# A change to a kernel

A Trainium2 kernel in Tile for eight cores. Each change is traced through the code before it is run; then its result is given, and at the end why.

## The inputs

From the reference program:

~~~python
kernel_name = 'mk_vit_tower_d1_tok_img512_r4_0a3ec5'
~~~

The reference program's inputs, by name, type and shape, before any split over the cores:

~~~text
x: bfloat16 [64, 3, 224, 224]
L0_tok_w: bfloat16 [128, 768]
L0_tok_b: bfloat16 [128]
L0_attn_Wq: bfloat16 [512, 128]
L0_attn_Wkv: bfloat16 [1024, 128]
L0_attn_Wo: bfloat16 [128, 512]
L0_ffn_router_w: bfloat16 [11, 128]
L0_ffn_W1: bfloat16 [6, 128, 341]
L0_ffn_b1: bfloat16 [6, 341]
L0_ffn_W2: bfloat16 [6, 341, 128]
L0_ffn_b2: bfloat16 [6, 128]
~~~

## The kernel

This version passes the check below.

~~~python
from contextlib import ExitStack
import concourse.bass as bass
import concourse.tile as tile
from concourse import mybir
from concourse.replica_groups import PhysicalAddress, get_dma_mask_from_physical, logical_to_physical_core_id
BF = mybir.dt.bfloat16
F32 = mybir.dt.float32
I32 = mybir.dt.int32
ET = mybir.EngineType
U32 = mybir.dt.uint32
AF = mybir.ActivationFunctionType
OP = mybir.AluOpType
AX = mybir.AxisListType
PARTS = [(6,), (5, 1), (4, 2), (4, 1, 1), (3, 3), (3, 2, 1), (3, 1, 1, 1), (2, 2, 2),
         (2, 2, 1, 1), (2, 1, 1, 1, 1), (1, 1, 1, 1, 1, 1)]
GROUP = [list(range(8))]
def input_shard_spec():
    return {"x": (None, None, "core_a", "core_b")}
def kernel(tc, ins, outs):
    nc = tc.nc
    ins = {k: v[:] for k, v in ins.items()}
    x = ins["x"]
    out = outs[0][:]
    es = ExitStack()
    def bc(ap, dim, n):
        shp = list(ap.shape)
        shp[dim] = n
        return ap.broadcast_to(shp)
    def after(inst, gate):
        tc.add_manual_dep(inst.ins, gate.ins.name,
                          mybir.DependencyInfo(mybir.DependencyClass.NoSync, mybir.DependencyReason.DATA),
                          reason="one table load")
    with es:
        con = es.enter_context(tc.sbuf_pool(name="con", bufs=1))
        wk = es.enter_context(tc.sbuf_pool(name="wk", bufs=2))
        big = es.enter_context(tc.psum_pool(name="big", bufs=3))
        sm = es.enter_context(tc.psum_pool(name="sm", bufs=2))
        pid = nc.sync.partition_id()
        hb = pid % 2
        xs = con.tile([128, 2, 64, 112], BF, name="xs")
        nc.scalar.preload_act_table_set("natural_log_exp_and_others")
        wt = con.tile([128, 1024], BF, name="wt")
        nc.scalar.dma_start(out=wt[:, 0:768], in_=ins["L0_tok_w"])
        def load(c, hf, s, r, w0, w1, d0):
            p0 = hf * 64 + c * 16
            nc.sync.dma_start(out=xs[p0:p0 + 16, s, :, d0:d0 + w1 - w0],
                              in_=x[:, c, bass.ds(hb * 64 + r * 16, 16), w0:w1].rearrange("b h w -> h b w"))
        for c in range(3):
            load(c, 0, 0, 0, 0, 64, 0)
            load(c, 0, 1, 1, 0, 64, 0)
        bt = con.tile([128, 128], BF, name="bt")
        nc.scalar.dma_start(out=bt[:], in_=bc(ins["L0_tok_b"].unsqueeze(0), 0, 128))
        wq = con.tile([128, 4, 128], BF, name="wq")
        nc.sync.dma_start(out=wq[:], in_=ins["L0_attn_Wq"].rearrange("(p c) d -> p c d", c=4))
        wkv = con.tile([128, 8, 128], BF, name="wkv")
        nc.sync.dma_start(out=wkv[:], in_=ins["L0_attn_Wkv"].rearrange("(p c) d -> p c d", c=8))
        wo = con.tile([128, 512], BF, name="wo")
        nc.sync.dma_start(out=wo[:], in_=ins["L0_attn_Wo"])
        for c in range(3):
            p0 = 64 + c * 16
            load(c, 1, 0, 2, 0, 64, 0)
            nc.sync.dma_start(out=xs[p0:p0 + 16, 1, :, 0:16],
                              in_=x[:, c, 48:64, 48:64].rearrange("b h w -> h b w"))
            nc.sync.dma_start(out=xs[p0:p0 + 16, 1, :, 16:64],
                              in_=x[:, c, 48:64, bass.ds(hb * 64, 48)].rearrange("b h w -> h b w"))
        for c in range(3):
            load(c, 0, 0, 0, 64, 112, 64)
            load(c, 0, 1, 1, 64, 112, 64)
            load(c, 1, 0, 2, 64, 96, 64)
            load(c, 1, 1, 2, 96, 112, 64)
        rw = con.tile([16, 128], BF, name="rw")
        nc.sync.dma_start(out=rw[0:11], in_=ins["L0_ffn_router_w"])
        w1s, w2s, b1s = [], [], []
        SLOT = {0: [(0, 0)], 1: [(0, 1)], 2: [(0, 2), (1, 3)], 3: [(1, 4)], 4: [(1, 5)],
                5: [(1, 6), (2, 7)], 6: [(2, 8)], 7: [(2, 9)]}
        for g in range(2):
            b1r = con.tile([8, 128], BF, name=f"b1r_{g}")
            fb = ins["L0_ffn_b1"][3 * g:3 * g + 3].rearrange("e f -> (e f)")
            nc.vector.memset(b1r[:], 0.0)
            nc.sync.dma_start(out=b1r[0:7], in_=fb[0:896].rearrange("(t p) -> t p", p=128))
            nc.sync.dma_start(out=b1r[7:8, 0:127], in_=fb[896:1023].unsqueeze(0))
            b1s.append(b1r)
        b2b = con.tile([128, 6, 128], BF, name="b2b")
        for g in range(2):
            w1 = con.tile([128, 1024], BF, name=f"w1_{g}")
            nc.vector.memset(w1[:, 1023:1024], 0.0)
            nc.sync.dma_start(out=w1[:, 0:1023].rearrange("p (e f) -> p e f", e=3),
                              in_=ins["L0_ffn_W1"][3 * g:3 * g + 3].rearrange("e d f -> d e f"))
            w2 = con.tile([128, 10, 128], BF, name=f"w2_{g}")
            nc.vector.memset(w2[:, 2:4], 0.0)
            nc.vector.memset(w2[:, 6:8], 0.0)
            nc.vector.memset(w2[:, 9], 0.0)
            f2 = ins["L0_ffn_W2"][3 * g:3 * g + 3].rearrange("e f d -> (e f) d")
            nc.sync.dma_start(out=w2[:, 0:2], in_=f2[0:256].rearrange("(t p) d -> p t d", p=128))
            nc.sync.dma_start(out=w2[0:85, 2], in_=f2[256:341])
            nc.sync.dma_start(out=w2[85:128, 3], in_=f2[341:384])
            nc.sync.dma_start(out=w2[:, 4:6], in_=f2[384:640].rearrange("(t p) d -> p t d", p=128))
            nc.sync.dma_start(out=w2[0:42, 6], in_=f2[640:682])
            nc.sync.dma_start(out=w2[42:128, 7], in_=f2[682:768])
            nc.sync.dma_start(out=w2[:, 8], in_=f2[768:896])
            nc.sync.dma_start(out=w2[0:127, 9], in_=f2[896:1023])
            if g == 0:
                nc.sync.dma_start(out=b2b[:], in_=bc(ins["L0_ffn_b2"].unsqueeze(0), 0, 128))
            w1s.append(w1)
            w2s.append(w2)
        ident = con.tile([128, 128], BF, name="ident")
        nc.gpsimd.memset(ident[:], 0.0)
        nc.gpsimd.affine_select(out=ident[:], in_=ident[:], pattern=[[-1, 128]], compare_op=OP.not_equal,
                                fill=1.0, base=0, channel_multiplier=1)
        nc.vector.memset(wt[:, 768:1024], 0.0)
        mask = con.tile([128, 2, 64], BF, name="mask")
        nc.gpsimd.memset(mask[:], 0.0)
        for tr in range(2):
            sg = 1 if tr else -1
            for X in range(2):
                v = mask[X * 64:X * 64 + 64, tr]
                nc.gpsimd.affine_select(out=v, in_=v, pattern=[[sg, 64]], compare_op=OP.is_ge,
                                        fill=-8.0e6, base=0, channel_multiplier=-sg)
        sel = con.tile([128, 8, 64], BF, name="sel")
        for X in range(2):
            nc.vector.tensor_copy(
                out=sel[X * 64:X * 64 + 64],
                in_=bc(ident[X * 64:X * 64 + 64, X * 64:X * 64 + 8].unsqueeze(2), 2, 64))
        pw = con.tile([128, 11, 6], F32, name="pw")
        nc.vector.memset(pw[:], 0.0)
        for i, p in enumerate(PARTS):
            j = 0
            while j < len(p):
                k = j
                while k < len(p) and p[k] == p[j]:
                    k += 1
                nc.vector.memset(pw[:, i, j:k], p[j] / 6.0)
                j = k
        iota = con.tile([128, 11], F32, name="iota")
        nc.gpsimd.iota(iota[:], pattern=[[1, 11]], base=0, channel_multiplier=0,
                       allow_small_or_imprecise_dtypes=True)
        onesb = con.tile([128, 1], BF, name="onesb")
        nc.vector.memset(onesb[:], 1.0)
        one0 = con.tile([128, 128], BF, name="one0")
        nc.vector.memset(one0[:], 0.0)
        nc.vector.memset(one0[0:1], 1.0)
        epsb = con.tile([128, 1], F32, name="epsb")
        nc.vector.memset(epsb[:], 1e-5)
        mpads = []
        for i in range(2):
            mp = con.tile([128, 128], BF, name=f"mpad{i}")
            nc.vector.memset(mp[:], 0.0)
            mpads.append(mp)
        h2 = con.tile([128, 16, 128], F32, name="h2")
        y2T = con.tile([128, 2048], BF, name="y2T")
        nc.gpsimd.memset(h2[:, 13:16], 0.0)
        nc.gpsimd.memset(h2[64:128, 12], 0.0)
        nc.gpsimd.memset(y2T[:, 1600:2048], 0.0)
        vs = con.tile([128, 13, 8, 65], BF, name="vs")
        nc.vector.memset(vs[:, :, :, 64:65], 1.0)
        wtT = con.tile([128, 16, 128], BF, name="wtT")
        pt = big.tile([128, 2048], BF, name="pt", tag="big")
        for pwi in range(16):
            ap = wt[:].rearrange("p (c h w) -> p (c h) w", c=4, h=16)[:, :, pwi]
            for hf in range(2):
                nc.tensor.transpose(pt[hf * 64:hf * 64 + 64, pwi * 128:(pwi + 1) * 128], ap, ident[:])
        warm = big.tile([128, 1024], F32, name="warm", tag="big")
        for i in range(8):
            nc.tensor.matmul(warm[:, (i % 2) * 512:(i % 2) * 512 + 512], lhsT=ident[:], rhs=wt[:, 0:512],
                             start=True, stop=True)
        wtTf = wtT[:].rearrange("p a b -> p (a b)")
        nc.vector.tensor_copy(out=wtTf[:, 0:1024], in_=pt[:, 0:1024])
        nc.scalar.copy(out=wtTf[:, 1024:2048], in_=pt[:, 1024:2048])
        qkvT = con.tile([128, 12, 128], BF, name="qkvT")
        woT = con.tile([128, 4, 128], BF, name="woT")
        rwT = con.tile([128, 2, 16], BF, name="rwT")
        b1T = con.tile([128, 2, 8], F32, name="b1T")
        def prep_qkv():
            pt2 = big.tile([128, 2048], BF, name="pt2", tag="big")
            for c in range(12):
                nc.tensor.transpose(pt2[:, c * 128:(c + 1) * 128], wq[:, c] if c < 4 else wkv[:, c - 4], ident[:])
            q2 = qkvT[:].rearrange("p a b -> p (a b)")
            src_q = pt2[:, 0:512].rearrange("d (c p) -> d c p", c=4)
            src_kv = pt2[:, 512:1536].rearrange("d (c p) -> d c p", c=8)
            nc.vector.tensor_copy(out=q2[:, 0:512].rearrange("d (p c) -> d c p", c=4), in_=src_q)
            nc.scalar.copy(out=q2[:, 512:1024].rearrange("d (p c) -> d c p", c=8), in_=src_kv[:, :, 0:64])
            nc.vector.tensor_copy(out=q2[:, 1024:1536].rearrange("d (p c) -> d c p", c=8), in_=src_kv[:, :, 64:128])
        def prep_wo():
            pt3 = sm.tile([128, 1024], BF, name="pt3", tag="sm")
            for c in range(4):
                nc.tensor.transpose(pt3[:, c * 128:(c + 1) * 128], wo[:, c * 128:(c + 1) * 128], ident[:])
            nc.vector.tensor_copy(out=woT[:].rearrange("p a b -> p (a b)"), in_=pt3[:, 0:512])
        def prep_small():
            pt4 = sm.tile([128, 1024], BF, name="pt4", tag="sm")
            nc.tensor.transpose(pt4[:, 0:11], rw[0:11, :], ident[0:11, 0:11])
            for g in range(2):
                nc.tensor.transpose(pt4[:, 16 + 8 * g:24 + 8 * g], b1s[g][:], ident[0:8, 0:8])
            nc.vector.tensor_copy(out=rwT[:, 0, 0:11], in_=pt4[:, 0:11])
            nc.vector.tensor_scalar(out=rwT[:, 1, 0:11], in0=pt4[:, 0:11], scalar1=0.5, scalar2=None, op0=OP.mult)
            nc.vector.tensor_copy(out=b1T[:].rearrange("p a b -> p (a b)"), in_=pt4[:, 16:32])
        hs = con.tile([128, 13, 128], F32, name="hs")
        yT = con.tile([128, 1664], BF, name="yT")
        qT = con.tile([128, 4, 1600], BF, name="qT")
        kT = con.tile([128, 4, 1600], BF, name="kT")
        chunks = [(0, 4), (4, 8), (8, 12), (12, 13)]
        ach = [(2 * g, min(2 * g + 2, 13)) for g in range(7)]
        def npart(pos):
            return 64 if pos == 12 else 128
        gates = []
        def ln_a(src, p0, p1, nm, dve=False, pool=False):
            n = p1 - p0
            P = npart(p0)
            st = wk.tile([128, 4, 6], F32, name="st" + nm)
            mv = wk.tile([128, 4, 2], F32, name="mv" + nm)
            for i in range(n):
                nc.vector.bn_stats(out=st[0:P, i], in_=src[0:P, p0 + i])
                nc.vector.bn_aggr(out=mv[0:P, i], in_=st[0:P, i])
            rs = wk.tile([128, 4], F32, name="rs" + nm)
            if dve:
                v = wk.tile([128, 4], F32, name="lnv")
                vh = wk.tile([128, 4], F32, name="lnvh")
                t = wk.tile([128, 4], F32, name="lnt")
                it = wk.tile([128, 4], I32, name="lni")
                y0 = wk.tile([128, 4], I32, name="lny")
                nc.vector.tensor_scalar(out=v[0:P, 0:n], in0=mv[0:P, 0:n, 1], scalar1=1e-5, scalar2=None, op0=OP.add)
                nc.vector.tensor_scalar(out=it[0:P, 0:n], in0=v[0:P, 0:n].bitcast(I32), scalar1=1, scalar2=None,
                                        op0=OP.logical_shift_right)
                nc.vector.tensor_scalar(out=vh[0:P, 0:n], in0=v[0:P, 0:n], scalar1=-0.5, scalar2=None, op0=OP.mult)
                nc.vector.tensor_scalar(out=y0[0:P, 0:n], in0=it[0:P, 0:n], scalar1=-1.0, scalar2=float(0x5f3759df),
                                        op0=OP.mult, op1=OP.add)
                y = y0[0:P, 0:n].bitcast(F32)
                for _ in range(2):
                    nc.vector.tensor_tensor(out=t[0:P, 0:n], in0=vh[0:P, 0:n], in1=y, op=OP.mult)
                    nc.vector.tensor_tensor(out=t[0:P, 0:n], in0=t[0:P, 0:n], in1=y, op=OP.mult)
                    nc.vector.scalar_tensor_tensor(out=rs[0:P, 0:n], in0=t[0:P, 0:n], scalar=1.5, in1=y,
                                                   op0=OP.add, op1=OP.mult)
                    y = rs[0:P, 0:n]
            else:
              nc.scalar.activation(rs[0:P, 0:n], mv[0:P, 0:n, 1], AF.Ln, bias=epsb[0:P])
              gates.append(nc.scalar.activation(rs[0:P, 0:n], rs[0:P, 0:n], AF.Exp, scale=-0.5))
            nb = wk.tile([128, 4], F32, name="nb" + nm)
            nc.vector.scalar_tensor_tensor(out=nb[0:P, 0:n], in0=mv[0:P, 0:n, 0], scalar=-1.0, in1=rs[0:P, 0:n],
                                           op0=OP.mult, op1=OP.mult)
            ybs = []
            for i in range(n):
                yb = wk.tile([128, 128], BF, name="yb" + nm, bufs=8)
                ybs.append(yb)
                if i % 2 == 0 or dve:
                    (nc.gpsimd if pool else nc.vector).tensor_scalar(out=yb[0:P], in0=src[0:P, p0 + i], scalar1=mv[0:P, i, 0:1],
                                            scalar2=rs[0:P, i:i + 1], op0=OP.subtract, op1=OP.mult)
                else:
                    nc.scalar.activation(yb[0:P], src[0:P, p0 + i], AF.Identity, scale=rs[0:P, i:i + 1],
                                         bias=nb[0:P, i:i + 1])
            return ybs
        def ln_b(ybs, dstT, p0, p1, dve=False):
            n = p1 - p0
            P = npart(p0)
            ps = sm.tile([128, 512], BF, name="lnps", tag="sm")
            for i in range(n):
                nc.tensor.transpose(ps[:, i * 128:i * 128 + P], ybs[i][0:P], ident[0:P, 0:P])
            w = n * 128 if P == 128 else 64
            (nc.vector.tensor_copy if dve else nc.scalar.copy)(out=dstT[:, p0 * 128:p0 * 128 + w], in_=ps[:, 0:w])
        def tok_lhs(pos, pwi):
            hf = HF[pos]
            xv = xs[hf * 64:hf * 64 + 48]
            if pos == 12:
                return xv[:, 0, :, 80 + pwi]
            col = (0, 1, 2, 3, 0, 1, 2, 3, 4, 5, 6, 4)[pos]
            return xv.rearrange("p s b w -> p (s b) w")[:, :, col * 16 + pwi]
        HF = (0, 0, 0, 0, 1, 1, 1, 1, 0, 0, 0, 1, 1)
        def estep(*poss):
            AB = big.tile([128, 2, 512], F32, name="emb", tag="big")
            for pwi in range(16):
                for pos in poss:
                    hf = HF[pos]
                    nc.tensor.matmul(AB[0:npart(pos), hf, 0:128], lhsT=tok_lhs(pos, pwi),
                                     rhs=wtT[hf * 64:hf * 64 + 48, pwi], start=(pwi == 0), stop=(pwi == 15))
            for pos in poss:
                P = npart(pos)
                nc.vector.tensor_tensor(out=hs[0:P, pos], in0=AB[0:P, HF[pos], 0:128], in1=bt[0:P], op=OP.add)
        def qk_mm(ci, split=False):
            p0, p1 = ach[ci]
            c0 = p0 * 128
            w = 64 if p0 == 12 else 256
            for dst, b0 in ((qT, 0), (kT, 4)):
                ps = big.tile([128, 4, 256], F32, name="qkps", tag="big")
                for j in range(4):
                    nc.tensor.matmul(ps[:, j, 0:w], lhsT=qkvT[:, b0 + j], rhs=yT[:, c0:c0 + w], start=True, stop=True)
                if split:
                    nc.scalar.copy(out=dst[:, 0:2, c0:c0 + w], in_=ps[:, 0:2, 0:w])
                    nc.vector.tensor_copy(out=dst[:, 2:4, c0:c0 + w], in_=ps[:, 2:4, 0:w])
                else:
                    nc.scalar.copy(out=dst[:, :, c0:c0 + w], in_=ps[:, :, 0:w])
        def v_mm(ci):
            p0, p1 = ach[ci]
            for pos in range(p0, p1):
                P = npart(pos)
                ps = sm.tile([128, 512], F32, name="vps", tag="sm")
                nc.tensor.matmul(ps[0:P], lhsT=yT[:, pos * 128:pos * 128 + P],
                                 rhs=qkvT[:, 8:12].rearrange("p a b -> p (a b)"), start=True, stop=True)
                eng = nc.vector.tensor_copy if pos % 2 == 0 else nc.scalar.copy
                eng(out=vs[0:P, pos, :, 0:64], in_=ps[0:P].rearrange("p (h d) -> p h d", h=8))
        def attention(gi):
            poss = [2 * gi, 2 * gi + 1] if gi < 6 else [12]
            nt = len(poss)
            Xs = [0, 1] if gi < 6 else [0]
            P = 64 * len(Xs)
            def masks(dst, tr, gate=None):
                for pi in range(2):
                    for X in Xs:
                        mm = nc.tensor.matmul(dst[X * 64:X * 64 + 64, pi, 0:nt].rearrange("p a b c -> p (a b) c"),
                                              lhsT=ident[pi * 64:pi * 64 + 64, pi * 64:pi * 64 + 64],
                                              rhs=bc(mask[pi * 64:pi * 64 + 64, tr].unsqueeze(1), 1, nt * 4),
                                              start=True, stop=False)
                        if gate is not None:
                            after(mm, gate)
            def prod(dst, a, b, fin):
                for ti, pos in enumerate(poss):
                    for c in range(4):
                        for X in Xs:
                            for pi in range(2):
                                cols = slice(pos * 128 + X * 64, pos * 128 + X * 64 + 64)
                                nc.tensor.matmul(dst[X * 64:X * 64 + 64, pi, ti, c],
                                                 lhsT=a[pi * 64:pi * 64 + 64, c, cols],
                                                 rhs=b[pi * 64:pi * 64 + 64, c, cols], start=False,
                                                 stop=(fin and ti == nt - 1 and c == 3))
            S = big.tile([128, 2, 2, 4, 64], F32, name="S", tag="big")
            masks(S, 0)
            prod(S, qT, kT, True)
            mp = mpads[gi % 2]
            nc.vector.tensor_reduce(out=mp[0:P].rearrange("p (a b) -> p a b", a=2)[:, :, 0:nt * 4],
                                    in_=S[0:P, :, 0:nt].rearrange("p a b c d -> p a (b c) d"),
                                    axis=AX.X, op=OP.max, negate=True)
            yield
            mps = sm.tile([128, 128], BF, name="mps", tag="sm")
            nc.tensor.transpose(mps[:, 0:P], mp[0:P], ident[0:P, 0:P])
            mT = wk.tile([128, 128], BF, name="mT")
            cp = nc.vector.tensor_copy(out=mT[:, 0:P], in_=mps[:, 0:P])
            yield
            ST = big.tile([128, 2, 2, 4, 64], F32, name="ST", tag="big")
            masks(ST, 1, cp)
            prod(ST, kT, qT, False)
            for ti, pos in enumerate(poss):
                for c in range(4):
                    for X in Xs:
                        for pi in range(2):
                            nc.tensor.matmul(ST[X * 64:X * 64 + 64, pi, ti, c],
                                             lhsT=sel[pi * 64:pi * 64 + 64, ti * 4 + c],
                                             rhs=mT[pi * 64:pi * 64 + 64, X * 64:X * 64 + 64],
                                             start=False, stop=(ti == nt - 1 and c == 3))
            PT = wk.tile([128, 2, 2, 4, 64], BF, name="PT")
            gates.append(nc.scalar.activation(PT[0:P, :, 0:nt].rearrange("p a b c d -> p a (b c) d"),
                                              ST[0:P, :, 0:nt].rearrange("p a b c d -> p a (b c) d"),
                                              AF.Exp, scale=0.125))
            yield
            ons = []
            for ti, pos in enumerate(poss):
                O = big.tile([128, 2, 512], F32, name="O", tag="big")
                def pv(X, pi):
                    for c in range(4):
                        yield (O[X * 64:X * 64 + 64, pi, c * 65:c * 65 + 65], PT[X * 64:X * 64 + 64, pi, ti, c],
                               vs[X * 64:X * 64 + 64, pos, 2 * c + pi])
                seq = []
                if len(Xs) == 2:
                    for a, b in zip(pv(0, 0), pv(1, 1)):
                        seq += [a, b]
                    for a, b in zip(pv(1, 0), pv(0, 1)):
                        seq += [a, b]
                else:
                    seq = list(pv(0, 0)) + list(pv(0, 1))
                for o_, l_, r_ in seq:
                    nc.tensor.matmul(o_, lhsT=l_, rhs=r_, start=True, stop=True)
                Ov = O[0:P, :, 0:260].rearrange("p a (c e) -> p a c e", e=65)
                rz = wk.tile([128, 2, 4], F32, name="rz")
                nc.vector.reciprocal(out=rz[0:P], in_=Ov[:, :, :, 64])
                on = wk.tile([128, 4, 2, 64], BF, name="on", bufs=4)
                nc.vector.tensor_tensor(out=on[0:P].rearrange("p c a d -> p a c d"), in0=Ov[:, :, :, 0:64],
                                        in1=bc(rz[0:P].unsqueeze(3), 3, 64), op=OP.mult)
                ons.append(on)
            yield
            oTs = []
            for ti, pos in enumerate(poss):
                ops = sm.tile([128, 512], BF, name="ops", tag="sm")
                for c in range(4):
                    nc.tensor.transpose(ops[:, c * 128:c * 128 + P], ons[ti][0:P, c].rearrange("p a d -> p (a d)"),
                                        ident[0:P, 0:P])
                oT = wk.tile([128, 4, 128], BF, name="oT", bufs=4)
                (nc.vector.tensor_copy if gi == 5 else nc.scalar.copy)(
                    out=oT[:, :, 0:P], in_=ops[:].rearrange("p (c t) -> p c t", c=4)[:, :, 0:P])
                oTs.append(oT)
            yield
            at = sm.tile([128, 2, 128], F32, name="at", tag="sm")
            for ti, pos in enumerate(poss):
                for c in range(4):
                    nc.tensor.matmul(at[0:P, ti], lhsT=oTs[ti][:, c, 0:P], rhs=woT[:, c],
                                     start=(c == 0), stop=(c == 3))
            nc.vector.tensor_tensor(out=h2[0:P, poss[0]:poss[0] + nt], in0=at[0:P, 0:nt],
                                    in1=hs[0:P, poss[0]:poss[0] + nt], op=OP.add)
            yield
        lg4 = con.tile([128, 4, 16], F32, name="lg4")
        nc.vector.memset(lg4[:], 0.0)
        def logits(ci):
            p0, p1 = chunks[ci]
            lgp = sm.tile([128, 16], F32, name="lgp", tag="sm")
            items = [(pos, X) for pos in range(p0, p1) for X in range(npart(pos) // 64)]
            for n, (pos, X) in enumerate(items):
                shared = pos == 4 and X == 1
                c0 = pos * 128 + X * 64
                for dup in range(2):
                    nc.tensor.matmul(lgp[dup * 64:dup * 64 + 64, 0:11], lhsT=y2T[:, c0:c0 + 64],
                                     rhs=rwT[:, 1 if shared else 0, 0:11], start=(n == 0), stop=(n == len(items) - 1))
            nc.vector.tensor_copy(out=lg4[:, ci, 0:11], in_=lgp[:, 0:11])
        gen, yb1, yb2 = {}, {}, {}
        def st(g):
            if g not in gen:
                gen[g] = attention(g)
            next(gen[g])
        def la(ci):
            yb1[ci] = ln_a(hs, *ach[ci], "a", pool=ci >= 3)
        def lb(ci):
            ln_b(yb1[ci], yT, *ach[ci])
        def l2a(ci):
            yb2[ci] = ln_a(h2, *chunks[ci], "b", ci == 2, ci != 2)
        def l2b(ci):
            ln_b(yb2[ci], y2T, *chunks[ci], ci == 2)
        ob = con.tile([128, 13, 128], BF, name="ob")
        def f1(g, ci, f2_):
            p0, p1 = chunks[ci]
            c0 = p0 * 128
            w = 64 if p0 == 12 else (p1 - p0) * 128
            ps = big.tile([128, 2, 512], F32, name="f1ps", tag="big")
            for j in range(2):
                f = f2_ * 2 + j
                nc.tensor.matmul(ps[:, j, 0:w], lhsT=w1s[g][:, f * 128:(f + 1) * 128], rhs=y2T[:, c0:c0 + w],
                                 start=True, stop=True)
            for j in range(2):
                f = f2_ * 2 + j
                nc.scalar.activation(gts[g][f][:, c0:c0 + w], ps[:, j, 0:w], AF.Gelu, bias=b1T[:, g, f:f + 1])
        def f2_mm(g, ci, e, ps, first=True, last=True):
            p0, p1 = chunks[ci]
            P = npart(p0)
            nc.tensor.matmul(ps, lhsT=one0[:, 0:P], rhs=bc(b2b[:, 3 * g + e].unsqueeze(1), 1, p1 - p0),
                             start=first, stop=False)
            ks = [(f, s) for f in range(8) for (ee, s) in SLOT[f] if ee == e]
            for i in range(p1 - p0):
                for n_, (f, s) in enumerate(ks):
                    nc.tensor.matmul(ps[:, i], lhsT=gts[g][f][:, (p0 + i) * 128:(p0 + i) * 128 + P],
                                     rhs=w2s[g][:, s], start=False,
                                     stop=(last and i == p1 - p0 - 1 and n_ == len(ks) - 1))
        SL = ((0, 1, 2, 3), (7, 8, 9, 10), (4, 5, 6, 11), (12,))
        def f2_ev(g, ci, e, ps, last=False):
            p0, p1 = chunks[ci]
            P = npart(p0)
            for i0, i1 in (((0, 3), (3, 4)) if last and ci == 2 else ((0, p1 - p0),)):
                dst = ob[0:P, SL[ci][i0]:SL[ci][i0] + i1 - i0] if last else h2[0:P, p0 + i0:p0 + i1]
                nc.vector.scalar_tensor_tensor(
                    out=dst, in0=ps[:, i0:i1], scalar=we[0:P, 3 * g + e:3 * g + e + 1], in1=h2[0:P, p0 + i0:p0 + i1],
                    op0=OP.mult, op1=OP.add)
        def bank_sm():
            t = sm.tile([128, 4, 128], F32, name="f2ps", tag="sm")
            return t[:]
        def bank_big():
            t = big.tile([128, 2, 4, 128], F32, name="f2pb", tag="big")
            return t[:, 0], t[:, 1]
        def f2_small(g):
            ps = bank_sm()[0:64]
            for e in range(3):
                f2_mm(g, 3, e, ps[:, e:e + 1], e == 0, e == 2)
            for e in range(3):
                f2_ev(g, 3, e, ps[:, e:e + 1], e == 2)
        gtt = con.tile([128, 8, 1600], BF, name="gtt")
        gts = [[gtt[:, f] for f in range(8)], [qT[:, f] for f in range(4)] + [kT[:, f] for f in range(4)]]
        we = con.tile([128, 6], F32, name="we")
        with tc.manual_schedule(engines={ET.PE}):
            estep(0)
            estep(1)
            la(0)
            prep_qkv()
            estep(2, 4)
            lb(0)
            qk_mm(0, True)
            estep(3, 5)
            st(0)
            la(1)
            v_mm(0)
            prep_wo()
            st(0)
            la(2)
            lb(1)
            st(0)
            qk_mm(1)
            st(1)
            estep(6, 8)
            st(0)
            estep(7, 9)
            v_mm(1)
            lb(2)
            la(3)
            st(1)
            qk_mm(2)
            st(1)
            st(0)
            st(2)
            st(0)
            estep(12)
            st(1)
            v_mm(2)
            lb(3)
            la(6)
            st(2)
            qk_mm(3)
            st(2)
            st(1)
            st(3)
            st(1)
            l2a(0)
            estep(10, 11)
            st(2)
            v_mm(3)
            lb(6)
            la(4)
            st(3)
            qk_mm(6)
            st(3)
            st(2)
            st(6)
            st(2)
            lb(4)
            st(3)
            v_mm(6)
            la(5)
            st(6)
            qk_mm(4)
            st(6)
            st(3)
            st(4)
            st(3)
            l2a(1)
            lb(5)
            st(6)
            v_mm(4)
            l2b(0)
            st(4)
            qk_mm(5)
            st(4)
            st(6)
            st(5)
            st(6)
            l2a(3)
            prep_small()
            logits(0)
            st(4)
            v_mm(5)
            l2b(1)
            st(5)
            st(5)
            st(4)
        with tc.manual_schedule(engines={ET.PE, ET.Activation}):
            pre = nc.scalar.preload_act_table_set("gelu_and_others")
            for gt_ in gates:
                after(pre, gt_)
            f1(0, 0, 0)
            st(4)
            st(5)
            logits(1)
            f1(0, 0, 1)
            st(5)
            l2b(3)
            f1(0, 0, 2)
            st(5)
            l2a(2)
            logits(3)
            f1(0, 0, 3)
            f1(0, 1, 0)
            f1(0, 1, 1)
            f1(0, 1, 2)
            l2b(2)
            f1(0, 1, 3)
            logits(2)
            for k in range(4):
                f1(0, 3, k)
            lg = con.tile([128, 16], F32, name="lg")
            nc.vector.tensor_reduce(out=lg[:], in_=lg4[:].rearrange("p c f -> p f c"), axis=AX.X, op=OP.add)
            lga = con.tile([128, 8, 16], F32, name="lga")
            with tc.collective(replica_groups=GROUP, shared_outs=[lga[:]], sems=1) as cc:
                (recv,) = cc.sems
                inc = cc.remote_dma_broadcast_einops(lga[:], lg[:], remote_sem=recv, repeat="R p f -> S p R f")
                cc.wait_inc(recv, inc, acquire=[lga[:]])
            ls = con.tile([128, 16], F32, name="ls")
            nc.vector.tensor_reduce(out=ls[:], in_=lga[:].rearrange("p r f -> p f r"), axis=AX.X, op=OP.add)
            m8 = con.tile([128, 8], F32, name="m8")
            i8 = con.tile([128, 8], U32, name="i8")
            nc.vector.max(out=m8[:], in_=ls[:, 0:11])
            nc.vector.max_index(out=i8[:], in_max=m8[:], in_values=ls[:, 0:11])
            i8f = con.tile([128, 8], F32, name="i8f")
            nc.vector.tensor_copy(out=i8f[:], in_=i8[:])
            dl = con.tile([128, 1], F32, name="dl")
            nc.vector.tensor_tensor(out=dl[:], in0=m8[:, 0:1], in1=m8[:, 1:2], op=OP.subtract)
            th = con.tile([128, 1], F32, name="th")
            nc.scalar.activation(th[:], dl[:], AF.Tanh, scale=0.5 / 196.0)
            q0 = [bank_sm(), bank_sm()]
            f2_mm(0, 0, 0, q0[0])
            f1(0, 2, 0)
            f2_mm(0, 0, 1, q0[1])
            f1(0, 2, 1)
            q0.append(None)
            q0[2], q10 = bank_big()
            f2_mm(0, 0, 2, q0[2])
            f1(0, 2, 2)
            f2_mm(0, 1, 0, q10)
            f1(0, 2, 3)
            w12 = con.tile([128, 2], F32, name="w12")
            nc.vector.tensor_scalar(out=w12[:, 0:1], in0=th[:], scalar1=0.5, scalar2=0.5, op0=OP.mult, op1=OP.add)
            nc.vector.tensor_scalar(out=w12[:, 1:2], in0=th[:], scalar1=-0.5, scalar2=0.5, op0=OP.mult, op1=OP.add)
            oh = con.tile([128, 2, 11], F32, name="oh")
            for k in range(2):
                nc.vector.tensor_scalar(out=oh[:, k], in0=iota[:], scalar1=i8f[:, k:k + 1], scalar2=w12[:, k:k + 1],
                                        op0=OP.is_equal, op1=OP.mult)
            sw = con.tile([128, 11], F32, name="sw")
            nc.vector.tensor_tensor(out=sw[:], in0=oh[:, 0], in1=oh[:, 1], op=OP.add)
            we6 = con.tile([128, 6, 11], F32, name="we6")
            nc.vector.tensor_tensor(out=we6[:], in0=pw[:].rearrange("p a e -> p e a"),
                                    in1=bc(sw[:].unsqueeze(1), 1, 6), op=OP.mult)
            nc.vector.tensor_reduce(out=we[:], in_=we6[:], axis=AX.X, op=OP.add)
            nc.vector.scalar_tensor_tensor(out=we[:], in0=we[:], scalar=1e-6, in1=we[:], op0=OP.is_gt, op1=OP.mult)
            any_ = con.tile([128, 1], BF, name="any_")
            nc.vector.tensor_reduce(out=any_[:], in_=we[:, 3:6], axis=AX.X, op=OP.max)
            nps = sm.tile([128, 16], F32, name="nps", tag="sm")
            nc.tensor.matmul(nps[0:1, 0:1], lhsT=any_[:], rhs=onesb[:], start=True, stop=True)
            need_i = con.tile([1, 1], I32, name="need_i")
            nc.vector.tensor_scalar(out=need_i[:], in0=nps[0:1, 0:1], scalar1=0.0, scalar2=None, op0=OP.is_gt)
            for e in range(3):
                f2_ev(0, 0, e, q0[e])
            f2_ev(0, 1, 0, q10)
            need = nc.values_load(need_i[0:1, 0:1], min_val=0, max_val=1)
            with tc.If(need != 0, preferred_fallthrough_block=True):
                with tc.For_i(0, 4, 1) as ci:
                    for k in range(4):
                        ps = big.tile([128, 2, 512], F32, name="r1ps", tag="big")
                        for j in range(2):
                            f = 2 * k + j
                            nc.tensor.matmul(ps[:, j], lhsT=w1s[1][:, f * 128:(f + 1) * 128],
                                             rhs=y2T[:, bass.ds(ci * 512, 512)], start=True, stop=True)
                        for j in range(2):
                            f = 2 * k + j
                            nc.scalar.activation(gts[1][f][:, 0:512], ps[:, j], AF.Gelu, bias=b1T[:, 1, f:f + 1])
                    bk = [*bank_big(), bank_sm()]
                    for e in range(3):
                        f2_mm(1, 0, e, bk[e])
                        hv = h2[:, bass.ds(ci * 4, 4)]
                        nc.vector.scalar_tensor_tensor(out=hv, in0=bk[e], scalar=we[:, 3 + e:4 + e], in1=hv,
                                                       op0=OP.mult, op1=OP.add)
        img = [con.tile([128, 8, 2, n, 128], BF, name=f"img{n}") for n in (4, 3)]
        def even(a, h, k):
            return a * 4 + 2 * h + k
        def pieces(stage, r):
            a, q, h = r // 4, (r // 2) % 2, r % 2
            lo, hi = ob[0:64], ob[64:128]
            up, dn = img[stage][0:64, :, q], img[stage][64:128, :, q]
            if stage == 0:
                out_ = [(up[:, even(a, h, 0), 0:4], lo[:, 0:4]),
                        (dn[:, a * 3 + 2 * h, 0:4], hi[:, 0:4]),
                        (up[:, even(a, h, 1), 0:4], lo[:, 7:11])]
                if h == 0:
                    out_ += [(dn[:, a * 3 + 1, 0:3], hi[:, 8:11]), (dn[:, a * 3 + 1, 3:4], hi[:, 7:8])]
                return out_
            out_ = [(up[:, even(a, h, 0), 0:3], lo[:, 4:7]),
                    (dn[:, a * 3 + 2 * h, 0:3], hi[:, 4:7]),
                    (up[:, even(a, h, 1), 0:2], lo[:, 11:13]),
                    (up[:, even(a, h, 1), 2:3], hi[:, 11:12])]
            if h == 1:
                out_.insert(0, (dn[:, a * 3 + 1, 0:3], hi[:, 8:11]))
            return out_
        def send(cc, stage):
            for arm in tc.SwitchCoreId([ET.Pool]):
                me = arm.logical % 8
                def phys(r):
                    return logical_to_physical_core_id(arm.logical - me + r, arm.node_id_4)
                pa = PhysicalAddress.from_phys(phys(0), node_id=arm.node_id_4)
                for dst, src in pieces(stage, me):
                    cc.remote_dma(dst.rearrange("p n d -> p (n d)"), src.rearrange("p n d -> p (n d)"),
                                  remote_sem=cc.sems[stage], pid=pa.pnc, routing_id=pa.rid,
                                  dma_engine_mask=get_dma_mask_from_physical(phys(me), phys(0)))
                if me == 0:
                    total = sum(len(pieces(stage, r)) * bin(get_dma_mask_from_physical(phys(r), phys(0))).count("1")
                                for r in range(8))
                    cc.wait_inc(cc.sems[stage], total, acquire=[img[stage][:]])
        def stores(stage):
            v = out.rearrange("b (a hh q w) d -> b a hh q (w d)", a=2, hh=7, q=2)
            w0, w1 = ((0, 512), (512, 896))[stage]
            for arm in tc.SwitchCoreId([ET.SP, ET.Activation]):
                if arm.logical % 8 == 0:
                    for par in range(2):
                        n = 4 - par
                        for a in range(2):
                            for q in range(2):
                                src = img[stage][par * 64:par * 64 + 64, a * n:a * n + n, q]
                                (nc.sync, nc.scalar)[q].dma_start(out=v[:, a, par::2, q, w0:w1],
                                                                  in_=src.rearrange("p h w d -> p h (w d)"))
        with tc.collective(replica_groups=GROUP, shared_outs=[img[0][:], img[1][:]], sems=2) as cc:
            with tc.manual_schedule(engines={ET.PE}):
                nc.vector.tensor_copy(out=ob[:, 0:4], in_=h2[:, 0:4])
                q1 = bank_big()
                for e in (1, 2):
                    f2_mm(0, 1, e, q1[e - 1])
                    f2_ev(0, 1, e, q1[e - 1], e == 2)
                send(cc, 0)
                stores(0)
                f2_small(0)
                q2 = [*bank_big(), bank_sm()]
                for e in range(3):
                    f2_mm(0, 2, e, q2[e])
                    f2_ev(0, 2, e, q2[e], e == 2)
            send(cc, 1)
            stores(1)
~~~

## The check

Each version is built for the chip and then run in the instruction-level simulator with its race detector on. The run must end, and the outputs must be finite and agree with the reference within bounds. A version can fail by a data race, a semaphore race, a deadlock, NaN or inf, wrong values, a read of memory that it has not written, or a refusal by the build. The simulator fills memory that was never written with NaN and refuses most reads of bytes that still belong to an earlier tile. Tile gives a tile its slot at its first write; tiles of one tag take their slots in the order in which the code first writes them, while other ready work may be reordered; a deadlock over slots is found when the kernel is built.

## Change 1, to the kernel above

~~~diff
--- before.py
+++ after.py
@@ -431,16 +431,17 @@
             for j in range(2):
                 f = f2_ * 2 + j
                 nc.scalar.activation(gts[g][f][:, c0:c0 + w], ps[:, j, 0:w], AF.Gelu, bias=b1T[:, g, f:f + 1])
-        def f2_mm(g, ci, e, ps, first=True, last=True):
+        def f2_mm(g, ci, e, ps, first=True, last=True, bias=False):
             p0, p1 = chunks[ci]
             P = npart(p0)
-            nc.tensor.matmul(ps, lhsT=one0[:, 0:P], rhs=bc(b2b[:, 3 * g + e].unsqueeze(1), 1, p1 - p0),
-                             start=first, stop=False)
+            if bias:
+                nc.tensor.matmul(ps, lhsT=one0[:, 0:P], rhs=bc(b2b[:, 3 * g + e].unsqueeze(1), 1, p1 - p0),
+                                 start=True, stop=False)
             ks = [(f, s) for f in range(8) for (ee, s) in SLOT[f] if ee == e]
             for i in range(p1 - p0):
                 for n_, (f, s) in enumerate(ks):
                     nc.tensor.matmul(ps[:, i], lhsT=gts[g][f][:, (p0 + i) * 128:(p0 + i) * 128 + P],
-                                     rhs=w2s[g][:, s], start=False,
+                                     rhs=w2s[g][:, s], start=(first and not bias and i == 0 and n_ == 0),
                                      stop=(last and i == p1 - p0 - 1 and n_ == len(ks) - 1))
         SL = ((0, 1, 2, 3), (7, 8, 9, 10), (4, 5, 6, 11), (12,))
         def f2_ev(g, ci, e, ps, last=False):
@@ -471,72 +472,72 @@
             estep(1)
             la(0)
             prep_qkv()
-            estep(2, 4)
             lb(0)
             qk_mm(0, True)
+            prep_wo()
+            estep(2, 4)
+            st(0)
             estep(3, 5)
+            la(1)
+            la(2)
             st(0)
-            la(1)
             v_mm(0)
-            prep_wo()
             st(0)
-            la(2)
             lb(1)
+            qk_mm(1, True)
+            estep(6, 8)
+            st(1)
             st(0)
-            qk_mm(1)
+            v_mm(1)
+            lb(2)
+            qk_mm(2)
             st(1)
-            estep(6, 8)
+            st(1)
             st(0)
             estep(7, 9)
-            v_mm(1)
-            lb(2)
             la(3)
-            st(1)
-            qk_mm(2)
-            st(1)
-            st(0)
             st(2)
             st(0)
-            estep(12)
             st(1)
             v_mm(2)
             lb(3)
-            la(6)
+            qk_mm(3)
             st(2)
-            qk_mm(3)
             st(2)
             st(1)
             st(3)
+            estep(12)
+            la(6)
             st(1)
             l2a(0)
-            estep(10, 11)
             st(2)
+            la(4)
             v_mm(3)
             lb(6)
-            la(4)
+            qk_mm(6)
             st(3)
-            qk_mm(6)
             st(3)
             st(2)
             st(6)
+            estep(10, 11)
+            la(5)
             st(2)
-            lb(4)
             st(3)
             v_mm(6)
-            la(5)
+            lb(4)
+            qk_mm(4)
             st(6)
-            qk_mm(4)
             st(6)
             st(3)
             st(4)
             st(3)
             l2a(1)
-            lb(5)
             st(6)
             v_mm(4)
             l2b(0)
+            lb(5)
+            qk_mm(5)
             st(4)
-            qk_mm(5)
             st(4)
             st(6)
             st(5)
@@ -568,10 +569,13 @@
             f1(0, 0, 3)
             f1(0, 1, 0)
             f1(0, 1, 1)
+            qa = bank_big()
+            f2_mm(0, 0, 0, qa[0])
             f1(0, 1, 2)
+            f2_mm(0, 0, 1, qa[1])
             l2b(2)
+            logits(2)
             f1(0, 1, 3)
-            logits(2)
             for k in range(4):
                 f1(0, 3, k)
             lg = con.tile([128, 16], F32, name="lg")
@@ -593,17 +597,10 @@
             nc.vector.tensor_tensor(out=dl[:], in0=m8[:, 0:1], in1=m8[:, 1:2], op=OP.subtract)
             th = con.tile([128, 1], F32, name="th")
             nc.scalar.activation(th[:], dl[:], AF.Tanh, scale=0.5 / 196.0)
-            q0 = [bank_sm(), bank_sm()]
-            f2_mm(0, 0, 0, q0[0])
             f1(0, 2, 0)
-            f2_mm(0, 0, 1, q0[1])
             f1(0, 2, 1)
-            q0.append(None)
-            q0[2], q10 = bank_big()
-            f2_mm(0, 0, 2, q0[2])
-            f1(0, 2, 2)
-            f2_mm(0, 1, 0, q10)
-            f1(0, 2, 3)
+            qs = [bank_sm(), bank_sm()]
+            f2_mm(0, 0, 2, qs[0])
             w12 = con.tile([128, 2], F32, name="w12")
             nc.vector.tensor_scalar(out=w12[:, 0:1], in0=th[:], scalar1=0.5, scalar2=0.5, op0=OP.mult, op1=OP.add)
             nc.vector.tensor_scalar(out=w12[:, 1:2], in0=th[:], scalar1=-0.5, scalar2=0.5, op0=OP.mult, op1=OP.add)
@@ -620,13 +617,31 @@
             nc.vector.scalar_tensor_tensor(out=we[:], in0=we[:], scalar=1e-6, in1=we[:], op0=OP.is_gt, op1=OP.mult)
             any_ = con.tile([128, 1], BF, name="any_")
             nc.vector.tensor_reduce(out=any_[:], in_=we[:, 3:6], axis=AX.X, op=OP.max)
-            nps = sm.tile([128, 16], F32, name="nps", tag="sm")
+            bsum = con.tile([128, 128], F32, name="bsum")
+            nc.vector.tensor_scalar(out=bsum[:], in0=b2b[:, 0], scalar1=we[:, 0:1], scalar2=None, op0=OP.mult)
+            for e in (1, 2):
+                nc.vector.scalar_tensor_tensor(out=bsum[:], in0=b2b[:, e], scalar=we[:, e:e + 1], in1=bsum[:],
+                                               op0=OP.mult, op1=OP.add)
+            for ci in (0, 1, 3, 2):
+                p0, p1 = chunks[ci]
+                P = npart(p0)
+                (nc.gpsimd if ci else nc.vector).tensor_tensor(
+                    out=h2[0:P, p0:p1], in0=h2[0:P, p0:p1], in1=bc(bsum[0:P].unsqueeze(1), 1, p1 - p0), op=OP.add)
+            f2_ev(0, 0, 0, qa[0])
+            f2_ev(0, 0, 1, qa[1])
+            f1(0, 2, 2)
+            f2_mm(0, 1, 0, qs[1])
+            nps = big.tile([128, 1024], F32, name="nps", tag="big")
             nc.tensor.matmul(nps[0:1, 0:1], lhsT=any_[:], rhs=onesb[:], start=True, stop=True)
             need_i = con.tile([1, 1], I32, name="need_i")
             nc.vector.tensor_scalar(out=need_i[:], in0=nps[0:1, 0:1], scalar1=0.0, scalar2=None, op0=OP.is_gt)
-            for e in range(3):
-                f2_ev(0, 0, e, q0[e])
-            f2_ev(0, 1, 0, q10)
+            f1(0, 2, 3)
+            q1 = bank_big()
+            f2_mm(0, 1, 1, q1[0])
+            f2_mm(0, 1, 2, q1[1])
+            f2_ev(0, 1, 0, qs[1])
+            f2_ev(0, 1, 1, q1[0])
+            f2_ev(0, 1, 2, q1[1])
             need = nc.values_load(need_i[0:1, 0:1], min_val=0, max_val=1)
             with tc.If(need != 0, preferred_fallthrough_block=True):
                 with tc.For_i(0, 4, 1) as ci:
@@ -639,30 +654,28 @@
                         for j in range(2):
                             f = 2 * k + j
                             nc.scalar.activation(gts[1][f][:, 0:512], ps[:, j], AF.Gelu, bias=b1T[:, 1, f:f + 1])
-                    bk = [*bank_big(), bank_sm()]
                     for e in range(3):
-                        f2_mm(1, 0, e, bk[e])
+                        bk = {e: bank_big()[0]}
+                        f2_mm(1, 0, e, bk[e], bias=True)
                         hv = h2[:, bass.ds(ci * 4, 4)]
                         nc.vector.scalar_tensor_tensor(out=hv, in0=bk[e], scalar=we[:, 3 + e:4 + e], in1=hv,
                                                        op0=OP.mult, op1=OP.add)
-        img = [con.tile([128, 8, 2, n, 128], BF, name=f"img{n}") for n in (4, 3)]
-        def even(a, h, k):
-            return a * 4 + 2 * h + k
+        img = [con.tile([128, n, 2, w, 128], BF, name=f"img{i}") for i, (n, w) in enumerate(((4, 4), (4, 4), (8, 3)))]
         def pieces(stage, r):
             a, q, h = r // 4, (r // 2) % 2, r % 2
             lo, hi = ob[0:64], ob[64:128]
             up, dn = img[stage][0:64, :, q], img[stage][64:128, :, q]
             if stage == 0:
-                out_ = [(up[:, even(a, h, 0), 0:4], lo[:, 0:4]),
-                        (dn[:, a * 3 + 2 * h, 0:4], hi[:, 0:4]),
-                        (up[:, even(a, h, 1), 0:4], lo[:, 7:11])]
+                return [(up[:, 2 * a + h, 0:4], lo[:, 0:4]), (dn[:, 2 * a + h, 0:4], hi[:, 0:4])]
+            if stage == 1:
+                out_ = [(up[:, 2 * a + h, 0:4], lo[:, 7:11])]
                 if h == 0:
-                    out_ += [(dn[:, a * 3 + 1, 0:3], hi[:, 8:11]), (dn[:, a * 3 + 1, 3:4], hi[:, 7:8])]
+                    out_ += [(dn[:, a, 0:3], hi[:, 8:11]), (dn[:, a, 3:4], hi[:, 7:8])]
                 return out_
-            out_ = [(up[:, even(a, h, 0), 0:3], lo[:, 4:7]),
+            out_ = [(up[:, a * 4 + 2 * h, 0:3], lo[:, 4:7]),
                     (dn[:, a * 3 + 2 * h, 0:3], hi[:, 4:7]),
-                    (up[:, even(a, h, 1), 0:2], lo[:, 11:13]),
-                    (up[:, even(a, h, 1), 2:3], hi[:, 11:12])]
+                    (up[:, a * 4 + 2 * h + 1, 0:2], lo[:, 11:13]),
+                    (up[:, a * 4 + 2 * h + 1, 2:3], hi[:, 11:12])]
             if h == 1:
                 out_.insert(0, (dn[:, a * 3 + 1, 0:3], hi[:, 8:11]))
             return out_
@@ -682,29 +695,37 @@
                     cc.wait_inc(cc.sems[stage], total, acquire=[img[stage][:]])
         def stores(stage):
             v = out.rearrange("b (a hh q w) d -> b a hh q (w d)", a=2, hh=7, q=2)
-            w0, w1 = ((0, 512), (512, 896))[stage]
             for arm in tc.SwitchCoreId([ET.SP, ET.Activation]):
                 if arm.logical % 8 == 0:
-                    for par in range(2):
-                        n = 4 - par
+                    for q in range(2):
+                        todo = []
+                        im = img[stage][:, :, q].rearrange("p h w d -> p h (w d)")
                         for a in range(2):
-                            for q in range(2):
-                                src = img[stage][par * 64:par * 64 + 64, a * n:a * n + n, q]
-                                (nc.sync, nc.scalar)[q].dma_start(out=v[:, a, par::2, q, w0:w1],
-                                                                  in_=src.rearrange("p h w d -> p h (w d)"))
-        with tc.collective(replica_groups=GROUP, shared_outs=[img[0][:], img[1][:]], sems=2) as cc:
+                            if stage == 0:
+                                todo += [(v[:, a, par::4, q, 0:512], im[par * 64:par * 64 + 64, 2 * a:2 * a + 2])
+                                         for par in range(2)]
+                            elif stage == 1:
+                                todo.append((v[:, a, 2::4, q, 0:512], im[0:64, 2 * a:2 * a + 2]))
+                            else:
+                                todo += [(v[:, a, par::2, q, 512:896],
+                                          im[par * 64:par * 64 + 64, a * (4 - par):(a + 1) * (4 - par)])
+                                         for par in range(2)]
+                        if stage == 1:
+                            todo.append((v[:, :, 3, q, 0:512], im[64:128, 0:2]))
+                        for o_, i_ in todo:
+                            (nc.sync, nc.scalar)[q].dma_start(out=o_, in_=i_)
+        with tc.collective(replica_groups=GROUP, shared_outs=[i_[:] for i_ in img], sems=3) as cc:
             with tc.manual_schedule(engines={ET.PE}):
-                nc.vector.tensor_copy(out=ob[:, 0:4], in_=h2[:, 0:4])
-                q1 = bank_big()
-                for e in (1, 2):
-                    f2_mm(0, 1, e, q1[e - 1])
-                    f2_ev(0, 1, e, q1[e - 1], e == 2)
+                f2_ev(0, 0, 2, qs[0], True)
+                nc.scalar.copy(out=ob[:, 7:11], in_=h2[:, 4:8])
                 send(cc, 0)
                 stores(0)
+                send(cc, 1)
+                stores(1)
                 f2_small(0)
                 q2 = [*bank_big(), bank_sm()]
                 for e in range(3):
                     f2_mm(0, 2, e, q2[e])
                     f2_ev(0, 2, e, q2[e], e == 2)
-            send(cc, 1)
-            stores(1)
+            send(cc, 2)
+            stores(2)
~~~

### Trace

1. The diff, in order.
- `f2_mm`: the bias matmul becomes optional (`bias=False`), and `start` moves to the first real matmul. Touches PSUM written bits.
- PE order of the first block: `estep`, `la`, `lb`, `qk_mm`, `v_mm` and `st` calls move; `qk_mm(1, True)`. Tags big, sm, yb, PT, on, oT and `mpads`.
- `qa = bank_big()` is filled between f1 calls; `logits(2)` moves.
- `q0`/`q10` are replaced by `qa` (big) and `qs` (sm); `q1` (big) moves from the tail to before the `If`; `nps` moves to tag big.
- New `bsum` [128,128] F32 is added to `h2`, by DVE for chunk 0 and GpSimd for 1, 3, 2.
- Loop under `If`: `bk` comes from big, with `bias=True`.
- `img` has three tiles; `pieces`, `stores` and `sems=3` follow.
- Tail: chunk 0 e=2 goes last into `ob`; `nc.scalar.copy(out=ob[:, 7:11], in_=h2[:, 4:8])`; three sends.

2. Written bits. With bias off, `start=(first and not bias and i == 0 and n_ == 0)` is True only on the first matmul of `ps[:, 0]`. Does `ps[:, 1]` then add onto old data? A bank_sm tile, or one half of bank_big, is 4*128*4 = 2048 B, one bank. The Trainium skill's PSUM page says a first_mm clears the whole bank's bits on the quadrants written; later columns find clear bits, overwrite and set. For chunks 0–2, P=128, so all four quadrants are cleared. For i=3, n_=0 overwrites and n_=1.. add. Closed.

3. `f2_small`: e=0 starts on `ps[:, 0:1]` with 64 partitions and clears quadrants 0 and 1 of the bank. e=1 and e=2 pass first False, land on clear columns and overwrite. Closed. In the loop `bias=True` starts with the bias over all four columns, then everything adds, as intended for group 1.

4. Does every group-0 product still get its bias exactly once? `bsum` = sum of `b2b[:, e]*we[:, e]` for e=0..2. `b2b` is broadcast by DMA to 128 partitions, so every row holds the bias. Loop `for ci in (0, 1, 3, 2)` adds it to chunks 0 to 3, with P=64 for chunk 3. All `f2_ev(0, ...)` calls follow in code and read `h2`. LayerNorm reads of `h2` (`l2a`) come earlier, so Tile orders the add behind them. Group 1 retains its own bias. Values agree.

5. New operands. GpSimd reads `h2` and `bsum`, both SBUF F32; no PSUM. DVE's `scalar_tensor_tensor` has b2b bf16 and bsum F32, both starting at partition 0, and `we` [P,1] F32. ACT copies F32 SBUF to bf16. `nps` is [128,1024] F32 = 4096 B, exactly a big slot. All legal. The Pool adds act on each core's own partitions, and consumers are on other engines under Tile's semaphores.

6. Attention order; a generator has six steps: S, transpose, ST/Exp, PV, oT, at.
- g0: st1 after `qk_mm(0)`; `v_mm(0)` before its third st and so before PV.
- g1: S after `qk_mm(1)`, PV after `v_mm(1)`. g2: S after `qk_mm(2)`; its PV follows `v_mm(2)`.
- g3: qk 3, then S; `v_mm(3)` precedes its fourth st. g6: `qk_mm(6)` then S; `v_mm(6)` precedes PV. g4: qk 4 before S, `v_mm(4)` before PV.
- g5: `qk_mm(5)` now precedes both `st(4)` calls, then st5; `v_mm(5)` precedes its PV in the next block.
- Each generator gets six calls: g4 five then one, g5 three then three.
LayerNorm sources: la1 and la2 follow `estep(3, 5)`, la3 follows `estep(7, 9)`, la6 follows `estep(12)`, la4 follows 8 and 9, la5 follows `estep(10, 11)`. `l2a(0)` follows g1's sixth step; `l2a(1)` follows g3's sixth. Closed.

7. Can PE's fixed order deadlock over slots? PT has two: the third, g2's, needs g0's PV, issued earlier; g3 needs g1's PV, g6 needs g2's, g4 needs g3's, g5 needs g6's, all earlier on PE. `on` (4 slots): g0's reads precede g1's PV, and g3's oT step precedes g6's PV. oT: every sixth step comes before a second later fifth step. yb has 8; la1 and la2 together hold four. `mpads[0]`: g0, g2, g6, g4 each transpose before the next writes; `mpads[1]`: g1, g3, g5 likewise. No cycle.

8. `qk_mm(1, True)`: qkps is 4*256*4 B; j 0–1 fill bank 0 and j 2–3 bank 1. ACT takes `0:2`, DVE `2:4`, so the two readers use different banks. Closed.

9. `qa` holds one of three big slots across the logits collective. Is anything starved? f1(0,1,2), f1(0,1,3), four f1(0,3,k), f1(0,2,0) and f1(0,2,1) cycle on the other two. f1(0,2,2) waits at most for an earlier Gelu, which in ACT order waits behind `th`; `th` waits on `lg`, whose logits matmuls are earlier on PE. `f2_ev` on qa depends on `we`, which needs no later PE work. Then `nps` and `q1` get slots after those readers. No cycle. Inputs of qa: f1(0,0,0..3) precede it; those of `qs[1]` and `q1`: f1(0,1,*) precede.

10. sm: `qs[0]` stays live across the `If`. Inside, only big is used (four r1ps and three bk per trip), so sm is not requested there. `q1` and `qs[1]` have their readers before the `If`. `f2_ev(0, 0, 2, qs[0], True)` then writes `ob[:, 0:4]` from product plus `h2`, which by then includes group 1. `f2_small` takes the other sm slot; q2's bank_sm follows readers already in code. Closed.

11. Images. Old rows: up index gives hh = 4h+2k, dn gives 4h+1 or 3. New stage 0: `up[:, 2 * a + h]` is hh 0,4 and dn is hh 1,5; `v[:, a, par::4]` selects 0,4 and 1,5, with `im[..., 2 * a:2 * a + 2]`: [64,2,512] both sides. Stage 1: up is hh 2,6 through `2::4`; dn[a] is hh 3 through `v[:, :, 3, q, 0:512]` with `im[64:128, 0:2]`. dn rows 2 and 3 of `img[1]` are never written and never read. Stage 2 retains four up and three dn rows per a, w=3, cols 512:896. All 7 rows are covered once. `ob[:, 7:11]` receives positions 4..7, matching `SL[1]`.

12. Semaphores: one per stage, `sems=3`, and `total` is computed from the same `pieces`. A stage-1 increment cannot satisfy the stage-0 wait. Core 0's Pool waits for stage 0 before sending stage 1, but other cores wait for no stage arrival from core 0, so no ring closes. Each send's source columns of `ob` are written before that send; later `ob` writes go to 4:7, 11 and 12.

13. Space: img was (8192+6144)*2 = 28672 B; now 8192+8192+12288 = 28672 B. Only `bsum` adds 512 B. The activation gates are still all appended before `pre`: the last Exp is g5's third step.

14. No fault follows from the printed lines. The riskiest access is `ps[:, i]` for i>0 without a start; the bank-wide clear at `i == 0 and n_ == 0` closes it. The next risk is qa held across the collective, closed by step 9. The forecast is that the version passes.

Verdict before the run: it passes the check (chance of passing: 83 in 100).

### Result

The version passed the check.

## Why change 1 passed

A near version deadlocked:

~~~text
concourse.bass_interp.DeadlockException: Deadlock detected!
Tile r1ps_2380 (needed by I-2367, BassTileConditionalBlock from kernel.py::645) is waiting for a slot of tag 'big' of pool 'big' (bufs=3); only 1 of that tag's slots is held (by f2pb_2322), but this control-flow block can't start until as many are free as its body uses.
If the tiles on a line above must be live at the same time, raise bufs= for their tag or give some of them another tag.
Core 0, ins I-2457, InstTensorScalarPtr from kernel.py::452 deadlocked waiting for instruction I-2448, InstTensorScalarPtr from kernel.py::660 to complete in instruction I-2457
[cut]
~~~

From that version to this one:

~~~diff
--- before.py
+++ after.py
@@ -642,4 +642,5 @@
             f2_ev(0, 1, 0, qs[1])
             f2_ev(0, 1, 1, q1[0])
+            f2_ev(0, 1, 2, q1[1])
             need = nc.values_load(need_i[0:1, 0:1], min_val=0, max_val=1)
             with tc.If(need != 0, preferred_fallthrough_block=True):
@@ -717,7 +718,7 @@
             with tc.manual_schedule(engines={ET.PE}):
                 f2_ev(0, 0, 2, qs[0], True)
+                nc.scalar.copy(out=ob[:, 7:11], in_=h2[:, 4:8])
                 send(cc, 0)
                 stores(0)
-                f2_ev(0, 1, 2, q1[1], True)
                 send(cc, 1)
                 stores(1)
~~~

The easiest place to break was the `big` tag around `with tc.If(need != 0, ...)`. The block's body takes `big` tiles for `r1ps` and, after this change, for `bank_big()[0]` in each of three passes. The message states the deciding rule: a control-flow block cannot start until as many slots of the tag are free as its body uses. With `bufs=3` and one slot held by an `f2pb`, the two that remained were too few. So every `big` tile written before the block must have its last reader before it.

The passing version meets this with `f2_ev(0, 1, 2, q1[1])` ahead of `values_load`. The near version put that reader in the tail, as `f2_ev(0, 1, 2, q1[1], True)`. That reader writes `ob` from `h2`, which the block's own `scalar_tensor_tensor` updates, so it had to follow the block while the block waited for its slot, and that is the cycle. The last line shown of the message agrees: by line count, 452 is the `scalar_tensor_tensor` of `f2_ev` and 660 is the block's own, and an instruction of the first waits for one of the second.

Because the product now reaches `h2` early, `ob[:, 7:11]` is filled by `nc.scalar.copy` from `h2[:, 4:8]` afterwards, so group 1 is included. `qs[0]` does cross the block, but it is an `sm` tile, and the body no longer uses `sm` since `bk` moved to `bank_big`. The kernel before the change read all of its `q0` and `q10` before the block.

The trace in hindsight. The forecast was right. Step 10 decided it: "`q1` and `qs[1]` have their readers before the `If`", with `qs[0]` in a tag the body does not request. It left unsaid that the block needs its slots free before it starts, and step 14 ranked the start flags and `qa` above this place.

Step 12 is false at "Core 0's Pool waits for stage 0 before sending stage 1": `cc.wait_inc` by default executes nothing and holds no engine; core 0's later accesses to `img[stage]` wait for the count. The conclusion of no ring stands. The pass settles steps 7 and 9 on slots for the build. The chip was not run.

To carry over. When a PSUM tile's reader is moved across a Tile `If`, count the slots of its tag that the block's body uses against those still held when the block starts. A tile may cross only in a tag that leaves the body enough free slots.
